# A change to a kernel

A Trainium2 kernel in raw Bass. Each change is traced through the code before it is run; then its result is given, and at the end why.

## The inputs

The reference program's inputs, by name, type and shape:

~~~text
x: float32 [8, 256, 256]
cond_1024: float32 [8, 256]
ctx_1024: float32 [8, 256, 256]
L0_xcond_q_mu: float32 [1, 1, 256]
L0_xcond_q_logsig: float32 [1, 1, 256]
L0_xcond_lnkv_g: float32 [256]
L0_xcond_lnkv_b: float32 [256]
L0_xcond_lnq_g: float32 [256]
L0_xcond_lnq_b: float32 [256]
L0_xcond_lnm_g: float32 [256]
L0_xcond_lnm_b: float32 [256]
L0_xcond_lnp_g: float32 [256]
L0_xcond_lnp_b: float32 [256]
L0_xcond_wk: float32 [256, 256]
L0_xcond_bk: float32 [256]
L0_xcond_wv: float32 [256, 256]
L0_xcond_bv: float32 [256]
L0_xcond_wq: float32 [256, 256]
L0_xcond_bq: float32 [256]
L0_xcond_wu: float32 [256, 256]
L0_xcond_bu: float32 [256]
L0_xcond_w1: float32 [256, 256]
L0_xcond_b1: float32 [256]
L0_xcond_w2: float32 [256, 256]
L0_xcond_b2: float32 [256]
L0_ffn_W_fc: float32 [1024, 256]
L0_ffn_ln_w: float32 [1024]
L0_ffn_ln_b: float32 [1024]
L0_ffn_W_proj: float32 [256, 1024]
~~~

## The kernel

This version passes the check below. Parts that the changes do not touch are left out, as marked.

~~~python
from contextlib import ExitStack
import concourse.bass as bass
from concourse import mybir
F32 = mybir.dt.float32
F16 = mybir.dt.float16
ALU = mybir.AluOpType
ACT = mybir.ActivationFunctionType
AX = mybir.AxisListType
B, N, K, D, H = 8, 256, 256, 256, 1024
ROUNDS = 3
P = 128
C2 = D // P
J2 = N // P
HT = H // P
HALF = 512
LOGIT_SCALE = float(D) ** 0.5
EPS_ATTN = 1e-8
LN_EPS = 1e-5
EPS_TERNARY = 1e-6
STEPS = 2 * B
LEAD = 6
CHUNK = 2 * H * D // P // (ROUNDS - 1) // B
RING = 2
COL = {name: C2 * i for i, name in enumerate(
    ["lnkv_g", "lnkv_b", "lnq_g", "lnm_g", "lnm_b", "bk", "bv", "b1"])}
COL_LNB = C2 * len(COL)
NCOL = COL_LNB + HT
ROW = {name: D * i for i, name in enumerate(["bu", "q_mu", "q_logsig", "lnp_g", "lnp_b", "b2"])}
ROWS_EARLY = 3 * D
ROW_LNW = D * len(ROW)
ROW_COND = ROW_LNW + H
NROW = ROW_COND + B * D
def build(nc, x, ctx_in, w_nat, w_tr, w_fc_t, w_proj_t, cols, rows, out):
    with ExitStack() as stack:
        def sb(name, shape, dt=F32):
            return stack.enter_context(nc.sbuf_tensor(name, [P] + shape, dt))
        def sem(name):
            return stack.enter_context(nc.semaphore(name))
        ps_t = [stack.enter_context(nc.psum_tensor(f"ps_t{i}", [P, HALF], F32)) for i in range(2)]
        ps_mid = [stack.enter_context(nc.psum_tensor(f"ps_mid{i}", [P, HALF], F32)) for i in range(2)]
        ps_low = [stack.enter_context(nc.psum_tensor(f"ps_low{i}", [P, 2, HALF], F32)) for i in range(2)]
        X = sb("X", [B, J2, D])
        S = sb("S", [B, J2, D])
        Y = sb("Y", [B, J2, D])
        XH = sb("XH", [B, J2, D])
        KT = sb("KT", [B, C2, N])
        V = sb("V", [B, J2, D + 2])
        XT = sb("XT", [2, C2, K])
        PR = sb("PR", [4, J2, K])
        GT = sb("GT", [4, C2, K])
# ... lines 51 to 78 left out
        cond_row = rowv[:, ROW_COND:].rearrange("p (b d) -> p b d", b=B)
        def row(name):
            return rowv[:, ROW[name]:ROW[name] + D]
        def col(name, c):
            return colv[:, COL[name] + c:COL[name] + c + 1]
        WK, WV, WU, W1, W2 = range(5)
        TK, TQ, TV = range(3)
# ... lines 86 to 89 left out
        GC = KT[:, :, :, :].rearrange("p b c n -> p (b c n)")[:, 2 * H:4 * H].rearrange("p (r h) -> p r h", r=2)
        XR = PR[:, 0:2]
        vf = V[:, :, :, :].rearrange("p b j d -> p (b j d)")
        def halves(at, n):
            return vf[:, at:at + n // 2].bitcast(F16)
# ... lines 95 to 120 left out
        rows_in = sem("rows_in")
        wkq_in = sem("wkq_in")
        wvu_in = sem("wvu_in")
        mlp_in = sem("mlp_in")
        ffn_in = sem("ffn_in")
        stored = sem("stored")
        consts = sem("consts")
        c_ready = sem("c_ready")
        w_prod = sem("w_prod")
        w_fold = sem("w_fold")
        cv_spread = sem("cv_spread")
        sig_ready = sem("sig_ready")
        xc_ready = sem("xc_ready")
        xq_ready = sem("xq_ready")
        xm_ready = sem("xm_ready")
        xf_ready = sem("xf_ready")
        x_scaled = sem("x_scaled")
        p_scaled = sem("p_scaled")
        y_ready = sem("y_ready")
        s_shifted = sem("s_shifted")
        t_ready = sem("t_ready")
        t_copied = sem("t_copied")
        mid_ready = sem("mid_ready")
        mid_read = sem("mid_read")
        low_ready = sem("low_ready")
        low_read = sem("low_read")
        max_ready = sem("max_ready")
        rinv_ready = sem("rinv_ready")
        attn_ready = sem("attn_ready")
        cinv_ready = sem("cinv_ready")
        mag_ready = sem("mag_ready")
        thr_ready = sem("thr_ready")
        below_ready = sem("below_ready")
        tern_ready = sem("tern_ready")
        lnb_parts = sem("lnb_parts")
        lnb_prod = sem("lnb_prod")
        lnb_copied = sem("lnb_copied")
        x1_ready = sem("x1_ready")
        x1_shifted = sem("x1_shifted")
        xth_ready = sem("xth_ready")
# ... lines 161 to 172 left out
        o_done = sem("o_done")
        dve_held, pool_held = sem("dve_held"), sem("pool_held")
        class Norm:
            def __init__(self, name, slots, used, per_item):
                self.slots = slots
                self.used, self.per_item = used, per_item
                self.st = sb(f"{name}_st", [slots, J2, 6])
                self.mv = sb(f"{name}_mv", [slots, J2, 2])
                self.ve = sb(f"{name}_ve", [slots, J2])
                self.nm = sb(f"{name}_nm", [slots, J2])
                self.ab = sb(f"{name}_ab", [slots, 2, J2])
                self.stats_done = sem(f"{name}_stats_done")
                self.moments = sem(f"{name}_moments")
                self.chain = sem(f"{name}_chain")
                self.coef = sem(f"{name}_coef")
        lnc, lnx = Norm("lnc", 2, xc_ready, 1), Norm("lnx", 2, y_ready, 2)
        lni, lnf = Norm("lni", 2, xq_ready, 1), Norm("lnf", 2, xf_ready, 2)
        lnq, lnm, lnp = (Norm(n, B, None, 0) for n in ("lnq", "lnm", "lnp"))
        x_v = x.rearrange("b (p j) d -> b p (j d)", j=J2)
        c_v = ctx_in.rearrange("b (p j) d -> b p (j d)", j=J2)
        o_v = out.rearrange("b (p j) d -> b p (j d)", j=J2)
        def flat(t, b):
            return t[:, b].rearrange("p j d -> p (j d)")
        def early(n):
            return isinstance(n, int) and n < 2
        def pairs(eng, step, start=0, lo=1, hi=B // 2 - 1):
            for b in range(start, 2 * lo):
                step(b, b % 2, b, None)
            with eng.Fori(lo, hi) as i:
                for u in range(2):
                    step(2 * i + u, u, None, None)
            for b in range(2 * hi, B):
                step(b, b % 2, None, b)
        def in_rounds(eng, step):
            for s in range(LEAD):
                step(0, s, False)
            with eng.Fori(0, ROUNDS - 1) as t:
                for s in range(LEAD, STEPS + LEAD):
                    step(t, s, False)
            for s in range(LEAD, STEPS + LEAD):
                step(ROUNDS - 1, s, True)
        def item(t, s, lag, last):
            i = s - lag
            if i < 0 or (last and i >= STEPS):
                return None
            return t + (i // STEPS), (i // B) % 2, i % B
        def ring(t, half, b):
            return t * STEPS + (B + half * B + b)
        T_FFN = B + ROUNDS * STEPS
        FFN_STEP = STEPS + 2
        Y_STEP = B + 4
        def bn_rows(dve, ln, at, tiles):
            dve.sem_inc(dve_held, 1)
            for j in range(J2):
                dve.bn_stats(ln.st[:, at, j], tiles[:, j]).then_inc(ln.stats_done, 1)
        def bn_sum(dve, ln, n, at):
            if ln.slots == 2 and not early(n):
                dve.wait_ge(ln.coef, n - 1)
            dve.wait_ge(ln.stats_done, J2 * n + J2)
            dve.sem_inc(dve_held, 1)
            for j in range(J2):
                dve.bn_aggr(ln.mv[:, at, j], ln.st[:, at, j]).then_inc(ln.moments, 1)
        def ln_coef(pool, ln, n, at, shift=True):
            if ln.slots == 2 and not early(n):
                pool.wait_ge(ln.used, (n - 1) * ln.per_item)
            pool.wait_ge(ln.moments, J2 * n + J2)
            pool.sem_inc(pool_held, 1)
            pool.tensor_scalar(ln.ve[:, at], ln.mv[:, at, :, 1], LN_EPS, None, ALU.add).then_inc(ln.chain, 1)
            if not shift:
                pool.wait_ge(ln.chain, n + 1)
                pool.tensor_tensor(ln.ab[:, at, 0], ln.ve[:, at], mhalf[:], ALU.pow).then_inc(ln.coef, 1)
                return
            pool.tensor_scalar(ln.nm[:, at], ln.mv[:, at, :, 0], -1.0, None, ALU.mult).then_inc(ln.chain, 1)
            pool.wait_ge(ln.chain, n * 3 + 2)
            pool.tensor_tensor(ln.ab[:, at, 0], ln.ve[:, at], mhalf[:], ALU.pow).then_inc(ln.chain, 1)
            pool.wait_ge(ln.chain, n * 3 + 3)
            pool.tensor_tensor(ln.ab[:, at, 1], ln.nm[:, at], ln.ab[:, at, 0], ALU.mult).then_inc(ln.coef, 1)
        def ln_apply(act, ln, n, at, src, dst, ready):
            act.wait_ge(ln.coef, n + 1)
            for j in range(J2):
                last = act.activation(dst[:, j], src[:, j], ACT.Identity,
                                      bias=ln.ab[:, at, 1, j:j + 1], scale=ln.ab[:, at, 0, j:j + 1])
            last.then_inc(ready, 1)
        def centre_gain(dve, ln, n, at, src, dst, gain, done):
            dve.wait_ge(ln.moments, J2 * n + J2)
            for j in range(J2):
                dve.scalar_tensor_tensor(out=dst[:, j], in0=src[:, j], scalar=ln.mv[:, at, j, 0:1], in1=gain,
                                         op0=ALU.subtract, op1=ALU.mult).then_inc(done, 1)
        def rstd_shift(dve, ln, n, at, src, dst, shift, done, ready):
            dve.wait_ge(ln.coef, n + 1)
            dve.wait_ge(done, J2 * n + J2)
            for j in range(J2):
                dve.scalar_tensor_tensor(out=dst[:, j], in0=src[:, j], scalar=ln.ab[:, at, 0, j:j + 1], in1=shift,
                                         op0=ALU.mult, op1=ALU.add).then_inc(ready, 1)
        def blocks_t(pe, dst, src):
            for c in range(C2):
                for j in range(J2):
                    last = pe.transpose(dst[:, c * K + j * P:c * K + (j + 1) * P],
                                        src[:, j, c * P:(c + 1) * P], ident[:])
            last.then_inc(t_ready, 1)
        def product(pe, dst, lhs_t, rhs, n=D):
            for m in range(2):
                for c in range(2):
                    last = pe.matmul(dst(m), lhs_t[:, c, m * P:(m + 1) * P], rhs[:, c, 0:n],
                                     start=(c == 0), stop=(c == 1))
            return last
        def side(ps):
            return lambda m: ps[:, m * D:(m + 1) * D]
        def copy_xt(act, s, u):
            act.wait_ge(t_ready, s + 1)
            act.wait_ge(mid_ready, s + 1)
            act.activation(XT[:, u].rearrange("p c k -> p (c k)"), ps_t[u][:], ACT.Copy).then_inc(t_copied, 1)
        FOLD_CK, FOLD_CV, FOLD_KQ, FOLD_K, FOLD_V, FOLD_ALL = 1, 2, 4, 8, 12, 15
        TERN_ALL = (ROUNDS - 1) * B
        block = stack.enter_context(nc.Block())
        @block.sync
        def _(sp):
            for b in range(B):
                for dst, src, s in ((S, c_v, ctx_in_sem[b % 2]), (X, x_v, x_in_sem[b % 2])):
                    if b >= 2:
                        sp.wait_ge(s, 16 * (b // 2))
                    sp.dma_start(flat(dst, b), src[b]).then_inc(s, 16)
            sp.dma_start(wn[:, W1:W2 + 1].rearrange("p w c d -> p w (c d)"),
                         w_nat[3:5].rearrange("w p n -> p w n")).then_inc(mlp_in, 16)
# ... lines 297 to 300 left out
            with sp.Fori(0, B) as b:
                sp.wait_ge(o_done, 2 * b + 2)
                sp.dma_start(o_v[b], flat(X, b)).then_inc(stored, 16)
            sp.wait_ge(stored, 16 * B)
        @block.gpsimd
        def _(pool):
# ... lines 307 to 309 left out
            pool.memset(V[:, :, :, D:D + 1], 1.0).then_inc(consts, 1)
            pool.wait_ge(consts, 1)
            pool.affine_select(out=ident[:], in_=ident[:], compare_op=ALU.not_equal, fill=1.0, base=0,
                               pattern=[[-1, P]], channel_multiplier=1).then_inc(consts, 1)
            pool.wait_ge(consts, 5)
            def prologue(b, u, first, last):
                if last is None:
                    ln_coef(pool, lnc, b + 2, u)
                if first is None or first >= 1:
                    ln_coef(pool, lni, b - 1, 1 - u)
                if last is None or last < B - 1:
                    ln_coef(pool, lnx, b + 1, 1 - u, shift=False)
            ln_coef(pool, lnc, 0, 0)
            ln_coef(pool, lnc, 1, 1)
            ln_coef(pool, lnx, 0, 0, shift=False)
            pairs(pool, prologue)
            ln_coef(pool, lni, B - 1, 1)
            def x1(b):
                pool.wait_ge(y_ready, ROUNDS * J2 * B + J2 * b + J2)
                pool.sem_inc(pool_held, 1)
                pool.tensor_tensor(flat(X, b), flat(X, b), flat(Y, b), ALU.add).then_inc(x1_ready, 1)
            def rstd_g(r, rt):
                if not early(r):
                    pool.wait_ge(o_done, r - 1)
                pool.wait_ge(sq_done, 2 * r + 2)
                pool.sem_inc(pool_held, 1)
                pool.tensor_scalar(grstd[:, rt, 0:1], qsum[:, rt, 0:1], qsum[:, rt, 1:2], H * LN_EPS,
                                   ALU.add, ALU.add).then_inc(g_chain, 1)
                pool.wait_ge(g_chain, 2 * r + 1)
                pool.tensor_tensor(grstd[:, rt, 1:2], grstd[:, rt, 0:1], mhalf[:, 0:1], ALU.pow).then_inc(g_chain, 1)
                pool.wait_ge(g_chain, 2 * r + 2)
                pool.sem_inc(pool_held, 1)
                pool.tensor_scalar(grstd[:, rt, 2:3], grstd[:, rt, 1:2], float(H) ** 0.5, None, ALU.mult)\
                    .then_inc(grstd_ready, 1)
            def ffn(b, u, rt, last=None):
                if rt == 0:
                    rstd_g(2 * b - 1, 1)
                else:
                    if last is None:
                        ln_coef(pool, lnf, b + 2, u, shift=False)
                    rstd_g(2 * b, 0)
                    pool.wait_ge(xf_ready, 2 * b + 2)
                    pool.sem_inc(pool_held, 1)
                    pool.tensor_tensor(flat(X, b), flat(X, b), lnb_out[:].rearrange("p j d -> p (j d)"),
                                       ALU.add).then_inc(x1_shifted, 1)
            def into_ffn(s):
                if 0 <= s - Y_STEP < B:
                    x1(s - Y_STEP)
                if s in (STEPS - 1, STEPS + 1):
                    k = (s - STEPS + 1) // 2
                    ln_coef(pool, lnf, k, k, shift=False)
                if s == FFN_STEP + 1:
                    pool.wait_ge(lnb_copied, 3)
                    ffn(0, 0, 1)
            def rounds(t, s, last):
                if s == 0:
                    pool.wait_ge(rows_in, 16)
                    for b in range(B):
                        pool.tensor_tensor(cond_row[:, b], cond_row[:, b], row("b2"), ALU.add).then_inc(c_ready, 1)
                    pool.wait_ge(c_ready, B)
                if it := item(t, s, 3, last):
                    r, half, b = it
                    if half == 0:
                        ln_coef(pool, lnm, r * B + b, b)
                    else:
                        ln_coef(pool, lnp, r * B + b, b, shift=False)
                if it := item(t, s, -3, last):
                    r, half, b = it
                    if half == 0 and s + 3 >= STEPS:
                        ln_coef(pool, lnq, (r - 1) * B + b, b)
                if it := item(t, s, 4, last):
                    r, half, b = it
                    if half == 0:
                        pool.wait_ge(xm_ready, r * B + (b + 1))
                        for j in range(J2):
                            pool.tensor_tensor(S[:, b, j], S[:, b, j], cond_row[:, b], ALU.add)\
                                .then_inc(s_shifted, 1)
                if last:
                    into_ffn(s)
            in_rounds(pool, rounds)
            def both(b, u, first, last):
                ffn(b, u, 0, last)
                ffn(b, u, 1, last)
            pairs(pool, both, start=1)
            rstd_g(2 * B - 1, 1)
        @block.scalar
        def _(act):
            def load(dst, src, s):
                act.dma_start(dst, src).then_inc(s, 16)
            load(wn[:, WK].rearrange("p c d -> p (c d)"), w_nat[0], wkq_in)
            load(colv[:], cols, cols_in)
            load(wt[:, TK:TQ + 1].rearrange("p w c d -> p w (c d)"), w_tr[0:2].rearrange("w p n -> p w n"), wkq_in)
            load(wn[:, WV:WU + 1].rearrange("p w c d -> p w (c d)"), w_nat[1:3].rearrange("w p n -> p w n"), wvu_in)
            load(wt[:, TV].rearrange("p c d -> p (c d)"), w_tr[2], wvu_in)
            load(rowv[:, 0:ROWS_EARLY], rows[0:ROWS_EARLY].rearrange("(a n) -> a n", a=1)
                 .broadcast_to([P, ROWS_EARLY]), bu_in)
            act.sem_inc(t_copied, RING)
            act.sem_inc(mid_read, 2 * RING)
            ln_apply(act, lnc, 0, 0, S[:, 0], XR[:, 0], xc_ready)
            act.wait_ge(bu_in, 16)
            act.activation(row("q_logsig"), row("q_logsig"), ACT.Exp).then_inc(sig_ready, 1)
            copy_xt(act, 0, 0)
            ln_apply(act, lnc, 1, 1, S[:, 1], XR[:, 1], xc_ready)
            def prologue(b, u, first, last):
                if last is None or last < B - 1:
                    copy_xt(act, b + 1, 1 - u)
                if last is None:
                    ln_apply(act, lnc, b + 2, u, S[:, b + 2], XR[:, u], xc_ready)
                act.wait_ge(w_fold, FOLD_K)
                act.wait_ge(mid_ready, b + (1 + RING))
                for c in range(C2):
                    act.activation(KT[:, b, c], ps_mid[u][:, c * N:(c + 1) * N], ACT.Identity,
                                   bias=kbias[:, c:c + 1], scale=kgain[:, c:c + 1]).then_inc(mid_read, 1)
                if first is None or first >= 1:
                    ln_apply(act, lni, b - 1, 1 - u, Y[:, b - 1], XH[:, b - 1], xq_ready)
            pairs(act, prologue)
            ln_apply(act, lni, B - 1, 1, Y[:, B - 1], XH[:, B - 1], xq_ready)
            def copy_high(b, u):
                act.wait_ge(t_ready, b + (T_FFN + 1))
                if not early(b):
                    act.wait_ge(f1_ready, 4 * b - 4)
                act.activation(XTh[:, u].rearrange("p c k -> p (c k)"), ps_t[0][:], ACT.Copy).then_inc(xth_ready, 1)
            def gelu_half(r, rt, h):
                act.wait_ge(f1_ready, 2 * r + (h + 1))
                if not early(r):
                    act.wait_ge(gc_done, 2 * r - 2)
                act.activation(Gf[:, rt, h * HALF:(h + 1) * HALF], ps_mid[h][:], ACT.Gelu,
                               accum_out=gsum[:, rt, h:h + 1]).then_inc(gelu_done, 1)
            def square_half(r, rt, h):
                act.wait_ge(gneg_ready, r + 1)
                if not early(r):
                    act.wait_ge(grstd_ready, r - 1)
                act.activation(flat(XH, 2 * rt + h), Gf[:, rt, h * HALF:(h + 1) * HALF], ACT.Square, bias=gneg[:, rt:rt + 1],
                               accum_out=qsum[:, rt, h:h + 1]).then_inc(sq_done, 1)
            def high_half(r, rt, h):
                act.wait_ge(tg_ready, 2 * r + (h + 1))
                if not early(r):
                    act.wait_ge(o_ready, r - 1)
                act.activation(GTh[:, rt, 4 * h:4 * h + 4].rearrange("p t k -> p (t k)"), ps_low[rt][:, h],
                               ACT.Copy).then_inc(gth_ready, 1)
            def ffn(b, u, rt, last=None):
                r = 2 * b + rt
                gelu_half(r, rt, 0)
                gelu_half(r, rt, 1)
                if not (isinstance(r, int) and r == 0):
                    high_half(r - 1, 1 - rt, 0)
                    high_half(r - 1, 1 - rt, 1)
                square_half(r, rt, 0)
                square_half(r, rt, 1)
                if rt == 0 and (last is None or last < B - 1):
                    copy_high(b + 1, 1 - u)
            def into_ffn(s):
                if s == STEPS:
                    copy_high(0, 0)
                if s in (FFN_STEP, FFN_STEP + 1):
                    ffn(0, 0, s - FFN_STEP)
            def rounds(t, s, last):
                if it := item(t, s, 0, last):
                    r, half, b = it
                    copy_xt(act, ring(r, half, b), b % 2)
                if s in (1, 2) and isinstance(t, int) and t == 0 and not last:
                    act.wait_ge(ffn_in, 32)
                    raw = wf[:, (s - 1) * C2 * H:s * C2 * H]
                    act.activation(w3[:, (s - 1) * C2 * H:s * C2 * H], raw, ACT.Abs,
                                   accum_out=absum[:, s - 1:s]).then_inc(mag_ready, 1)
                if it := item(t, s, -2, last):
                    r, half, b = it
                    if half == 0 and s + 2 >= STEPS:
                        ln_apply(act, lnq, (r - 1) * B + b, b, Y[:, b], XH[:, b], xq_ready)
                if it := item(t, s, 4, last):
                    r, half, b = it
                    if half == 0:
                        ln_apply(act, lnm, r * B + b, b, S[:, b], XH[:, b], xm_ready)
                if it := item(t, s, 1, last):
                    r, half, b = it
                    n = ring(r, half, b)
                    dst = PR if half == 0 else GT
                    if half == 0:
                        act.wait_ge(max_ready, r * B + (b + 1))
                    else:
                        act.wait_ge(mid_ready, n + (1 + RING))
                    if b >= 4:
                        act.wait_ge(low_ready, n - 4 + 1)
                    for j in range(2):
                        src = ps_mid[b % 2][:, j * K:(j + 1) * K]
                        if half == 0:
                            act.activation(dst[:, b % 4, j], src, ACT.Exp, bias=nmax[:, b, j:j + 1],
                                           accum_out=rsum[:, b, j:j + 1]).then_inc(mid_read, 1)
                        else:
                            act.activation(dst[:, b % 4, j], src, ACT.Gelu, bias=b1fold[:, j:j + 1])\
                               .then_inc(mid_read, 1)
                if last:
                    into_ffn(s)
            in_rounds(act, rounds)
            def both(b, u, first, last):
                ffn(b, u, 0, last)
                ffn(b, u, 1, last)
# ... lines 507 to 510 left out
        def _(dve):
            dve.sem_inc(low_read, 2 * RING)
            def rows_c(b, u):
                dve.wait_ge(ctx_in_sem[u], 8 * b + (16 - 8 * u))
                bn_rows(dve, lnc, u, S[:, b])
            def rows_x(b, u):
                dve.wait_ge(x_in_sem[u], 8 * b + (16 - 8 * u))
                bn_rows(dve, lnx, u, X[:, b])
            def rows_y(b, u):
                dve.wait_ge(y_ready, J2 * b + J2)
                bn_rows(dve, lni, u, Y[:, b])
            rows_c(0, 0)
# ... lines 523 to 525 left out
            dve.tensor_tensor(ckv[:, 0:2, 0], ps_low[0][:, 0, 0:2], colv[:, COL["bk"]:COL["bk"] + 2],
                              ALU.add).then_inc(w_fold, 1)
            rows_c(1, 1)
            rows_x(0, 0)
# ... lines 530 to 532 left out
            dve.tensor_tensor(ckv[:, 2:4, 0], ps_low[0][:, 1, 0:2], colv[:, COL["bv"]:COL["bv"] + 2],
                              ALU.add).then_inc(w_fold, 1)
            for c in range(C2):
                dve.tensor_scalar(Wkq[:, c], ps_mid[0][:, c * D:(c + 1) * D], col("lnkv_g", c), None,
                                  ALU.mult).then_inc(w_fold, 1)
            for c in range(C2):
                dve.tensor_scalar(kgain[:, c:c + 1], col("lnq_g", c), LOGIT_SCALE, None, ALU.mult).then_inc(w_fold, 1)
            dve.wait_ge(w_prod, 4)
            for c in range(C2):
                dve.tensor_scalar(kbias[:, c:c + 1], ps_low[1][:, 0, c:c + 1], col("lnq_g", c), LOGIT_SCALE,
                                  ALU.mult, ALU.mult).then_inc(w_fold, 1)
            dve.wait_ge(w_fold, FOLD_CV)
            dve.wait_ge(consts, 5)
            for c in range(C2):
                dve.tensor_scalar(bcol[:, c], ones[:], ckv[:, 2 + c], None, ALU.mult).then_inc(cv_spread, 1)
            dve.wait_ge(w_prod, 5)
            for c in range(C2):
                dve.tensor_scalar(Wvu[:, c], ps_mid[1][:, c * D:(c + 1) * D], col("lnkv_g", c), None,
                                  ALU.mult).then_inc(w_fold, 1)
            dve.wait_ge(bu_in, 16)
            dve.wait_ge(w_prod, 6)
            for j in range(J2):
                dve.tensor_tensor(vbias[:, j], ps_low[1][:, 1, 0:D], row("bu"), ALU.add).then_inc(w_fold, 1)
            dve.wait_ge(sig_ready, 1)
            def prologue(b, u, first, last):
# ... lines 558 to 567 left out
                if last is None or last < B - 1:
                    bn_sum(dve, lnx, b + 1, 1 - u)
                centre_gain(dve, lnx, b, u, X[:, b], XH[:, b], row("q_logsig"), x_scaled)
                dve.wait_ge(low_ready, b + 1)
                if isinstance(b, int) and b == 0:
                    dve.wait_ge(w_fold, FOLD_V)
                dve.tensor_tensor(V[:, b, :, 0:D], ps_low[u][:, 0].rearrange("p (j d) -> p j d", j=J2), vbias[:],
                                  ALU.add).then_inc(low_read, 2)
                rstd_shift(dve, lnx, b, u, XH[:, b], Y[:, b], row("q_mu"), x_scaled, y_ready)
            pairs(dve, prologue)
            rows_y(B - 1, 1)
            bn_sum(dve, lni, B - 1, 1)
            dve.wait_ge(mlp_in, 16)
            for c in range(C2):
                dve.tensor_scalar(W1g[:, c], wn[:, W1, c], col("lnm_g", c), None, ALU.mult).then_inc(w_fold, 1)
            dve.wait_ge(w_prod, 7)
            dve.tensor_tensor(b1fold[:], ps_low[0][:, 1, 0:2], colv[:, COL["b1"]:COL["b1"] + 2],
                              ALU.add).then_inc(w_fold, 1)
            dve.tensor_copy(lnbh[:], colv[:, COL_LNB:COL_LNB + HT]).then_inc(lnb_parts, 1)
            dve.wait_ge(lnb_parts, 1)
            dve.tensor_tensor(lnbl[:], colv[:, COL_LNB:COL_LNB + HT], lnbh[:], ALU.subtract).then_inc(lnb_parts, 1)
            def stats_f(b, u):
                dve.wait_ge(x1_ready, b + 1)
                bn_rows(dve, lnf, u, X[:, b])
                bn_sum(dve, lnf, b, u)
            def apply_f(b, u):
                dve.wait_ge(lnf.coef, b + 1)
                if not early(b):
                    dve.wait_ge(t_ready, b + (T_FFN - 1))
                for j in range(J2):
                    dve.tensor_scalar(XR[:, u, j], X[:, b, j], lnf.mv[:, u, j, 0:1], lnf.ab[:, u, 0, j:j + 1],
                                      ALU.subtract, ALU.mult).then_inc(xf_ready, 1)
            def low_parts(b, u):
                dve.wait_ge(xth_ready, b + 1)
                if not early(b):
                    dve.wait_ge(f1_ready, 4 * b - 4)
                dve.tensor_tensor(XTl[:, u].rearrange("p c k -> p (c k)"), ps_t[0][:],
                                  XTh[:, u].rearrange("p c k -> p (c k)"), ALU.subtract).then_inc(xtl_ready, 1)
            def centre(r, rt):
                dve.wait_ge(gelu_done, 2 * r + 2)
                if not early(r):
                    dve.wait_ge(sq_done, 2 * r - 2)
                dve.tensor_scalar(gneg[:, rt:rt + 1], gsum[:, rt, 0:1], gsum[:, rt, 1:2], -1.0 / H,
                                  ALU.add, ALU.mult).then_inc(gneg_ready, 1)
                if not early(r):
                    dve.wait_ge(tg_ready, 2 * r - 2)
                dve.wait_ge(gneg_ready, r + 1)
                for h in range(2):
                    dve.scalar_tensor_tensor(out=GC[:, rt, h * HALF:(h + 1) * HALF],
                                             in0=Gf[:, rt, h * HALF:(h + 1) * HALF], scalar=gneg[:, rt:rt + 1],
                                             in1=rowv[:, ROW_LNW + h * HALF:ROW_LNW + (h + 1) * HALF],
                                             op0=ALU.add, op1=ALU.mult).then_inc(gc_done, 1)
            def low_half(r, rt, h):
                dve.wait_ge(gth_ready, 2 * r + (h + 1))
                if not early(r):
                    dve.wait_ge(o_ready, r - 1)
                dve.tensor_tensor(GTl[:, rt, 4 * h:4 * h + 4].rearrange("p t k -> p (t k)"), ps_low[rt][:, h],
                                  GTh[:, rt, 4 * h:4 * h + 4].rearrange("p t k -> p (t k)"), ALU.subtract)\
                   .then_inc(gtl_ready, 1)
            def result(b, r, rt):
                dve.wait_ge(o_ready, r + 1)
                dve.wait_ge(grstd_ready, r + 1)
                dve.wait_ge(x1_shifted, b + 1)
                dve.scalar_tensor_tensor(out=X[:, b, rt], in0=ps_t[1][:, 0:D], scalar=grstd[:, rt, 2:3],
                                         in1=X[:, b, rt], op0=ALU.mult, op1=ALU.add).then_inc(o_done, 1)
            def ffn(b, u, rt, last=None):
                r = 2 * b + rt
                first = isinstance(b, int) and b == 0
                if rt == 0 and last is None:
                    stats_f(b + 2, u)
                centre(r, rt)
                if not first:
                    result(b - 1, r - 2, rt)
                if rt == 1 or not first:
                    low_half(r - 1, 1 - rt, 0)
                    low_half(r - 1, 1 - rt, 1)
                if rt == 0 and (last is None or last < B - 1):
                    low_parts(b + 1, 1 - u)
                if rt == 1 and last is None:
                    apply_f(b + 2, u)
            def into_ffn(s):
                if s == STEPS - 3:
                    dve.wait_ge(lnb_prod, 1)
                    dve.tensor_copy(lnb_row[0:1, :], ps_low[0][0:1, 1, 0:D]).then_inc(lnb_copied, 1)
                if s == STEPS - 2:
                    dve.wait_ge(lnb_prod, 2)
                    for j in range(J2):
                        dve.tensor_copy(lnb_out[:, j], ps_low[0][:, 1, D:2 * D]).then_inc(lnb_copied, 1)
                if s in (STEPS - 2, STEPS):
                    k = (s - STEPS + 2) // 2
                    stats_f(k, k)
                if s in (STEPS - 1, STEPS + 1):
                    k = (s - STEPS + 1) // 2
                    apply_f(k, k)
                if s == STEPS:
                    low_parts(0, 0)
                if s in (FFN_STEP, FFN_STEP + 1):
                    ffn(0, 0, s - FFN_STEP)
            def rounds(t, s, last):
                head = isinstance(t, int) and not last
                at_q = item(t, s, -3, last)
                at_q = at_q if at_q and at_q[1] == 0 and s + 3 >= STEPS else None
                if it := item(t, s, 2, last):
                    r, half, b = it
                    if half == 0:
                        dve.wait_ge(mid_read, ring(r, half, b) * 2 + (2 + 2 * RING))
                        dve.reciprocal(rinv[:, b], rsum[:, b]).then_inc(rinv_ready, 1)
                if it := item(t, s, 4, last):
                    r, half, b = it
                    if half == 1:
                        rstd_shift(dve, lnp, r * B + b, b, XH[:, b], Y[:, b], row("lnp_b"), p_scaled, y_ready)
                if it := item(t, s, 2, last):
                    r, half, b = it
                    if half == 0:
                        dve.wait_ge(rinv_ready, r * B + (b + 1))
                        for j in range(J2):
                            dve.tensor_scalar(PR[:, b % 4, j], PR[:, b % 4, j], rinv[:, b, j:j + 1], EPS_ATTN,
                                              ALU.mult, ALU.add).then_inc(attn_ready, 1)
                if at_q:
                    r, half, b = at_q
                    dve.wait_ge(y_ready, r * (J2 * B) + (J2 * b + J2))
                    bn_rows(dve, lnq, b, Y[:, b])
                if it := item(t, s, 1, last):
                    r, half, b = it
                    if half == 0:
                        dve.wait_ge(mid_ready, ring(r, half, b) + (1 + RING))
                        dve.tensor_reduce(nmax[:, b], ps_mid[b % 2][:].rearrange("p (j k) -> p j k", j=J2), AX.X,
                                          ALU.max, negate=True).then_inc(max_ready, 1)
                if at_q:
                    r, half, b = at_q
                    bn_sum(dve, lnq, (r - 1) * B + b, b)
                chunk = None
                if not head and not last and s % 2 == 0:
                    k = (s - LEAD) // 2
                    chunk = (t * B + k) * CHUNK
                    cut = bass.ds(chunk, CHUNK)
                if it := item(t, s, 3, last):
                    r, half, b = it
                    n = ring(r, half, b)
                    ps = ps_low[b % 2]
                    dve.wait_ge(low_ready, n + 1)
                    if half == 0:
                        dve.reciprocal(cinv[:, b], ps[:, :, D:D + 1]).then_inc(cinv_ready, 1)
                        if chunk is not None:
                            ternary_below(t * B + k, cut)
                        dve.wait_ge(cinv_ready, r * B + (b + 1))
                        for j in range(J2):
                            dve.scalar_tensor_tensor(out=S[:, b, j], in0=ps[:, j, 0:D], scalar=cinv[:, b, j],
                                                     in1=Y[:, b, j], op0=ALU.mult, op1=ALU.add).then_inc(low_read, 1)
                        ln = lnm
                    else:
                        dve.wait_ge(s_shifted, r * (J2 * B) + (J2 * b + J2))
                        dve.tensor_tensor(flat(S, b), ps[:, 0], flat(S, b), ALU.add).then_inc(low_read, 2)
                        if chunk is not None:
                            ternary_below(t * B + k, cut)
                        ln = lnp
                    dve.wait_ge(low_read, 2 * n + (2 + 2 * RING))
                    bn_rows(dve, ln, b, S[:, b])
                    if chunk is not None:
                        ternary_above(t * B + k, cut, (t * B + k))
                    bn_sum(dve, ln, r * B + b, b)
                    if half == 1:
                        centre_gain(dve, lnp, r * B + b, b, S[:, b], XH[:, b], row("lnp_g"), p_scaled)
                if head and s == LEAD - 1:
                    dve.tensor_scalar(thr[:, 0], ps_low[0][:, 1, D + 2:D + 4], 1.0 / (H * D), EPS_TERNARY,
                                      ALU.mult, ALU.add).then_inc(thr_ready, 1)
                    dve.wait_ge(thr_ready, 1)
                    dve.tensor_scalar(thr[:, 1], thr[:, 0], -0.5, None, ALU.mult).then_inc(thr_ready, 1)
                    dve.wait_ge(thr_ready, 2)
                    dve.tensor_scalar(thr[:, 0], thr[:, 1], -1.0, None, ALU.mult).then_inc(thr_ready, 1)
                    dve.wait_ge(thr_ready, 3)
                if last:
                    into_ffn(s)
            def ternary_below(n, cut):
                dve.tensor_scalar(below[:], wf[:, cut], thr_now(1, n), None, ALU.is_lt).then_inc(below_ready, 1)
            def ternary_above(n, cut, done):
                dve.wait_ge(below_ready, n + 1)
                dve.scalar_tensor_tensor(out=w3[:, cut], in0=wf[:, cut], scalar=thr_now(0, n), in1=below[:],
                                         op0=ALU.is_gt, op1=ALU.subtract).then_inc(tern_ready, 1)
            def thr_now(sign, n):
                return thr[:, sign, bass.ds(n_pass[0], 1)]
            n_pass = [None]
            def rounds_with_pass(t, s, last):
                n_pass[0] = t
                rounds(t, s, last)
            in_rounds(dve, rounds_with_pass)
            def both(b, u, first, last):
                ffn(b, u, 0, last)
                ffn(b, u, 1, last)
# ... lines 757 to 762 left out
        def _(pe):
            pe.sem_inc(mid_ready, RING)
            pe.wait_ge(wkq_in, 32)
            pe.wait_ge(cols_in, 16)
            def column(dst, w, v):
                for m in range(C2):
                    for c in range(C2):
                        last = pe.matmul(dst[:, m:m + 1], w[:, c, m * P:(m + 1) * P], v(c),
                                         start=(c == 0), stop=(c == C2 - 1))
                return last
# ... lines 773 to 784 left out
            def context_t(b, u):
                pe.wait_ge(xc_ready, b + 1)
                pe.wait_ge(t_copied, b + 1)
                blocks_t(pe, ps_t[u], XR[:, u])
            def keys_values(b, u):
                pe.wait_ge(t_copied, b + (1 + RING))
                if isinstance(b, int) and b == 0:
                    pe.wait_ge(w_fold, FOLD_V)
                pe.wait_ge(low_read, 2 * b + 2)
                product(pe, side(ps_low[u][:, 0]), XT[:, u], Wvu).then_inc(low_ready, 1)
                pe.wait_ge(mid_read, 2 * b + 2)
                product(pe, side(ps_mid[u]), Wkq, XT[:, u]).then_inc(mid_ready, 1)
            context_t(0, 0)
            def prologue(b, u, first, last):
                if last is None or last < B - 1:
                    context_t(b + 1, 1 - u)
                keys_values(b, u)
# ... lines 802 to 805 left out
            def rows_t(b, u):
                pe.wait_ge(xf_ready, 2 * b + 2)
                if isinstance(b, int) and b == 0:
                    pe.wait_ge(t_copied, T_FFN + RING)
                else:
                    pe.wait_ge(xtl_ready, b)
                blocks_t(pe, ps_t[0], XR[:, u])
            def fc(b, u, r, rt):
                if rt == 0:
                    pe.wait_ge(xtl_ready, b + 1)
                for h in range(2):
                    if isinstance(r, int) and r == 0:
                        pe.wait_ge(mid_read, 2 * T_FFN + 2 * RING)
                    else:
                        pe.wait_ge(gelu_done, 2 * r + (h - 1))
                    parts = [(c, part) for c in range(C2) for part in (XTh, XTl)]
# ... lines 822 to 838 left out
            def proj(r, rt):
                pe.wait_ge(gtl_ready, 2 * r + 2)
                if not (isinstance(r, int) and r == 0):
                    pe.wait_ge(o_done, r)
                for k in range(HT):
                    for part in (GTh, GTl):
                        last = pe.matmul(ps_t[1][:, 0:D], part[:, rt, k], WpT[:, k],
                                         start=(k == 0 and part is GTh), stop=(k == HT - 1 and part is GTl))
                last.then_inc(o_ready, 1)
            def ffn(b, u, rt, last=None):
                r = 2 * b + rt
                first = isinstance(b, int) and b == 0
                fc(b, u, r, rt)
                if rt == 1 or not first:
                    hidden_t(r - 1, 1 - rt)
                if rt == 0 and (last is None or last < B - 1):
                    rows_t(b + 1, 1 - u)
                if not first:
                    proj(r - 2, rt)
            def into_ffn(s):
                if s == STEPS - 4:
                    pe.wait_ge(tern_ready, TERN_ALL)
                    pe.wait_ge(lnb_parts, 2)
                    for k in range(HT):
                        for part in (lnbh, lnbl):
                            last = pe.matmul(ps_low[0][0:1, 1, 0:D], part[:, k:k + 1], WpT[:, k],
                                             start=(k == 0 and part is lnbh), stop=(k == HT - 1 and part is lnbl))
                    last.then_inc(lnb_prod, 1)
                if s == STEPS - 3:
                    pe.wait_ge(lnb_copied, 1)
                    pe.matmul(ps_low[0][:, 1, D:2 * D], ones[0:1, :], lnb_row[0:1, :], start=True, stop=True)\
                      .then_inc(lnb_prod, 1)
                if s == STEPS:
                    rows_t(0, 0)
                if s in (FFN_STEP, FFN_STEP + 1):
                    ffn(0, 0, s - FFN_STEP)
            def rounds(t, s, last):
                if it := item(t, s, 0, last):
                    r, half, b = it
                    if half == 0:
                        pe.wait_ge(xq_ready, r * B + (b + 1))
                    else:
                        pe.wait_ge(xm_ready, r * B + (b + 1))
                    pe.wait_ge(t_copied, ring(r, half, b) + 1)
                    blocks_t(pe, ps_t[b % 2], XH[:, b])
                if it := item(t, s, 1, last):
                    r, half, b = it
                    n = ring(r, half, b)
                    pe.wait_ge(t_copied, n + (1 + RING))
                    pe.wait_ge(mid_read, 2 * n + 2)
                    if half == 0:
                        product(pe, side(ps_mid[b % 2]), KT[:, b], XT[:, b % 2]).then_inc(mid_ready, 1)
                    else:
                        product(pe, side(ps_mid[b % 2]), W1g, XT[:, b % 2]).then_inc(mid_ready, 1)
                if it := item(t, s, 3, last):
                    r, half, b = it
                    n = ring(r, half, b)
                    ps = ps_low[b % 2]
                    if half == 0:
                        pe.wait_ge(attn_ready, r * (J2 * B) + (J2 * b + J2))
                        pe.wait_ge(low_read, 2 * n + 2)
                        if isinstance(t, int) and s == 3 and not last:
                            pe.wait_ge(w_fold, FOLD_ALL)
                        if isinstance(t, int) and s == LEAD - 1 and not last:
                            pe.wait_ge(mag_ready, 2)
                            pe.matmul(ps[:, 1, D + 2:D + 4], ones[:], absum[:], start=True, stop=True)
                        product(pe, lambda m: ps[:, m, 0:D + 1], PR[:, b % 4], V[:, b], D + 1).then_inc(low_ready, 1)
                    else:
                        pe.wait_ge(mid_read, 2 * n + (2 + 2 * RING))
                        pe.wait_ge(low_read, 2 * n + 2)
                        product(pe, side(ps[:, 0]), GT[:, b % 4], wn[:, W2]).then_inc(low_ready, 1)
                if last:
                    into_ffn(s)
            in_rounds(pe, rounds)
            def both(b, u, first, last):
                ffn(b, u, 0, last)
                ffn(b, u, 1, last)
# ... lines 916 to 919 left out
def kernel(**inputs):
# ... lines 921 to 925 left out
    def tiles(w):
        r, c = w.shape
        return w.reshape(r // P, P, c).transpose(1, 0, 2).reshape(P, -1)
    def columns(v):
        return v.reshape(-1, P).T
# ... lines 931 to 940 left out
    arrays = {k: np.ascontiguousarray(v) for k, v in arrays.items()}
    nc = bacc.Bacc("TRN2", target_bir_lowering=False, num_devices=1)
    aps = [nc.dram_tensor(k, v.shape, mybir.dt.from_np(v.dtype), kind="ExternalInput").ap() for k, v in arrays.items()]
    out = nc.dram_tensor("out", g["x"].shape, F32, kind="ExternalOutput").ap()
# ... lines 945 to 948 left out
~~~

## The check

Each version is built for the chip and then run in the instruction-level simulator with its race detector on. The run must end, and the outputs must be finite and agree with the reference within bounds. A version can fail by a data race, a semaphore race, a deadlock, NaN or inf, wrong values, a read of memory that it has not written, or a refusal by the build. The simulator fills memory that was never written with NaN and refuses most reads of bytes that still belong to an earlier tile.

## Change 1, to the kernel above

~~~diff
--- before.py
+++ after.py
@@ -135,8 +135,10 @@
         xm_ready = sem("xm_ready")
         xf_ready = sem("xf_ready")
         x_scaled = sem("x_scaled")
+        xp_ready = sem("xp_ready")
         p_scaled = sem("p_scaled")
         y_ready = sem("y_ready")
+        x_shifted = sem("x_shifted")
         s_shifted = sem("s_shifted")
         t_ready = sem("t_ready")
         t_copied = sem("t_copied")
@@ -219,8 +221,7 @@
         def ring(t, half, b):
             return t * STEPS + (B + half * B + b)
         T_FFN = B + ROUNDS * STEPS
-        FFN_STEP = STEPS + 2
-        Y_STEP = B + 4
+        FFN_STEP = STEPS + 1
         def bn_rows(dve, ln, at, tiles):
             dve.sem_inc(dve_held, 1)
             for j in range(J2):
@@ -324,10 +325,6 @@
             ln_coef(pool, lnx, 0, 0, shift=False)
             pairs(pool, prologue)
             ln_coef(pool, lni, B - 1, 1)
-            def x1(b):
-                pool.wait_ge(y_ready, ROUNDS * J2 * B + J2 * b + J2)
-                pool.sem_inc(pool_held, 1)
-                pool.tensor_tensor(flat(X, b), flat(X, b), flat(Y, b), ALU.add).then_inc(x1_ready, 1)
             def rstd_g(r, rt):
                 if not early(r):
                     pool.wait_ge(o_done, r - 1)
@@ -353,10 +350,8 @@
                     pool.tensor_tensor(flat(X, b), flat(X, b), lnb_out[:].rearrange("p j d -> p (j d)"),
                                        ALU.add).then_inc(x1_shifted, 1)
             def into_ffn(s):
-                if 0 <= s - Y_STEP < B:
-                    x1(s - Y_STEP)
-                if s in (STEPS - 1, STEPS + 1):
-                    k = (s - STEPS + 1) // 2
+                if s in (STEPS - 2, STEPS):
+                    k = (s - STEPS + 2) // 2
                     ln_coef(pool, lnf, k, k, shift=False)
                 if s == FFN_STEP + 1:
                     pool.wait_ge(lnb_copied, 3)
@@ -367,16 +362,15 @@
                     for b in range(B):
                         pool.tensor_tensor(cond_row[:, b], cond_row[:, b], row("b2"), ALU.add).then_inc(c_ready, 1)
                     pool.wait_ge(c_ready, B)
-                if it := item(t, s, 3, last):
-                    r, half, b = it
-                    if half == 0:
-                        ln_coef(pool, lnm, r * B + b, b)
-                    else:
-                        ln_coef(pool, lnp, r * B + b, b, shift=False)
+                if last:
+                    into_ffn(s)
                 if it := item(t, s, -3, last):
                     r, half, b = it
                     if half == 0 and s + 3 >= STEPS:
                         ln_coef(pool, lnq, (r - 1) * B + b, b)
+                if it := item(t, s, 3, last):
+                    r, half, b = it
+                    ln_coef(pool, lnp if half else lnm, r * B + b, b)
                 if it := item(t, s, 4, last):
                     r, half, b = it
                     if half == 0:
@@ -384,8 +378,21 @@
                         for j in range(J2):
                             pool.tensor_tensor(S[:, b, j], S[:, b, j], cond_row[:, b], ALU.add)\
                                 .then_inc(s_shifted, 1)
-                if last:
-                    into_ffn(s)
+                        if last:
+                            for j in range(J2):
+                                pool.tensor_tensor(X[:, b, j], X[:, b, j], row("lnp_b"), ALU.add)\
+                                    .then_inc(x_shifted, 1)
+                    else:
+                        pool.wait_ge(p_scaled, r * (J2 * B) + (J2 * b + J2))
+                        if last:
+                            pool.wait_ge(x_shifted, J2 * b + J2)
+                            for j in range(J2):
+                                pool.tensor_tensor(X[:, b, j], X[:, b, j], XH[:, b, j], ALU.add)\
+                                    .then_inc(x1_ready, 1)
+                        else:
+                            for j in range(J2):
+                                pool.tensor_tensor(Y[:, b, j], XH[:, b, j], row("lnp_b"), ALU.add)\
+                                    .then_inc(y_ready, 1)
             in_rounds(pool, rounds)
             def both(b, u, first, last):
                 ffn(b, u, 0, last)
@@ -480,6 +487,8 @@
                     r, half, b = it
                     if half == 0:
                         ln_apply(act, lnm, r * B + b, b, S[:, b], XH[:, b], xm_ready)
+                    else:
+                        ln_apply(act, lnp, r * B + b, b, S[:, b], XH[:, b], xp_ready)
                 if it := item(t, s, 1, last):
                     r, half, b = it
                     n = ring(r, half, b)
@@ -587,7 +596,7 @@
             dve.wait_ge(lnb_parts, 1)
             dve.tensor_tensor(lnbl[:], colv[:, COL_LNB:COL_LNB + HT], lnbh[:], ALU.subtract).then_inc(lnb_parts, 1)
             def stats_f(b, u):
-                dve.wait_ge(x1_ready, b + 1)
+                dve.wait_ge(x1_ready, J2 * b + J2)
                 bn_rows(dve, lnf, u, X[:, b])
                 bn_sum(dve, lnf, b, u)
             def apply_f(b, u):
@@ -646,18 +655,18 @@
                 if rt == 1 and last is None:
                     apply_f(b + 2, u)
             def into_ffn(s):
-                if s == STEPS - 3:
+                if s == STEPS - 4:
                     dve.wait_ge(lnb_prod, 1)
                     dve.tensor_copy(lnb_row[0:1, :], ps_low[0][0:1, 1, 0:D]).then_inc(lnb_copied, 1)
                 if s == STEPS - 2:
                     dve.wait_ge(lnb_prod, 2)
                     for j in range(J2):
                         dve.tensor_copy(lnb_out[:, j], ps_low[0][:, 1, D:2 * D]).then_inc(lnb_copied, 1)
+                if s in (STEPS - 3, STEPS - 1):
+                    k = (s - STEPS + 3) // 2
+                    stats_f(k, k)
                 if s in (STEPS - 2, STEPS):
                     k = (s - STEPS + 2) // 2
-                    stats_f(k, k)
-                if s in (STEPS - 1, STEPS + 1):
-                    k = (s - STEPS + 1) // 2
                     apply_f(k, k)
                 if s == STEPS:
                     low_parts(0, 0)
@@ -672,10 +681,6 @@
                     if half == 0:
                         dve.wait_ge(mid_read, ring(r, half, b) * 2 + (2 + 2 * RING))
                         dve.reciprocal(rinv[:, b], rsum[:, b]).then_inc(rinv_ready, 1)
-                if it := item(t, s, 4, last):
-                    r, half, b = it
-                    if half == 1:
-                        rstd_shift(dve, lnp, r * B + b, b, XH[:, b], Y[:, b], row("lnp_b"), p_scaled, y_ready)
                 if it := item(t, s, 2, last):
                     r, half, b = it
                     if half == 0:
@@ -683,6 +688,13 @@
                         for j in range(J2):
                             dve.tensor_scalar(PR[:, b % 4, j], PR[:, b % 4, j], rinv[:, b, j:j + 1], EPS_ATTN,
                                               ALU.mult, ALU.add).then_inc(attn_ready, 1)
+                if it := item(t, s, 4, last):
+                    r, half, b = it
+                    if half == 1:
+                        dve.wait_ge(xp_ready, r * B + (b + 1))
+                        for j in range(J2):
+                            dve.tensor_tensor(XH[:, b, j], XH[:, b, j], row("lnp_g"), ALU.mult)\
+                               .then_inc(p_scaled, 1)
                 if at_q:
                     r, half, b = at_q
                     dve.wait_ge(y_ready, r * (J2 * B) + (J2 * b + J2))
@@ -726,8 +738,6 @@
                     if chunk is not None:
                         ternary_above(t * B + k, cut, (t * B + k))
                     bn_sum(dve, ln, r * B + b, b)
-                    if half == 1:
-                        centre_gain(dve, lnp, r * B + b, b, S[:, b], XH[:, b], row("lnp_g"), p_scaled)
                 if head and s == LEAD - 1:
                     dve.tensor_scalar(thr[:, 0], ps_low[0][:, 1, D + 2:D + 4], 1.0 / (H * D), EPS_TERNARY,
                                       ALU.mult, ALU.add).then_inc(thr_ready, 1)
@@ -868,7 +878,7 @@
                     pe.wait_ge(lnb_copied, 1)
                     pe.matmul(ps_low[0][:, 1, D:2 * D], ones[0:1, :], lnb_row[0:1, :], start=True, stop=True)\
                       .then_inc(lnb_prod, 1)
-                if s == STEPS:
+                if s == STEPS - 1:
                     rows_t(0, 0)
                 if s in (FFN_STEP, FFN_STEP + 1):
                     ffn(0, 0, s - FFN_STEP)
~~~

### Trace

1. Hunks in order.
- Semaphores `xp_ready` and `x_shifted` are added.
- `FFN_STEP` goes from 18 to 17, and `Y_STEP` goes.
- Pool `x1` (X += Y, one `x1_ready` per item) is removed.
- Pool `into_ffn`: `lnf` coefficients move to s = 14 and 16, and the `x1` call goes.
- Pool `rounds`: `into_ffn` moves first, and `lnp` coefficients now include the shift.
- Pool lag 4 gains X += lnp_b (`x_shifted`), X += XH (`x1_ready`) and Y = XH + lnp_b (`y_ready`).
- Act lag 4, half 1: `ln_apply(lnp)` from S into XH (`xp_ready`).
- DVE `stats_f` waits for `J2 * b + J2`.
- DVE `into_ffn`: the `lnb_row` copy moves to s = 12, `stats_f` to 13 and 15, `apply_f` to 14 and 16.
- DVE lag 4, half 1: `rstd_shift` is replaced by XH *= lnp_g (`p_scaled`). `centre_gain` on `lnp` is removed.
- PE: `rows_t(0, 0)` moves to s = 15.

2. Does the new `lnp` chain close within a step? Pool at lag 3 makes `lnp.coef`. Act at lag 4 waits `act.wait_ge(ln.coef, n + 1)`, writes XH and increments `xp_ready` once per item. DVE waits `r * B + (b + 1)`, multiplies both tiles and gives `p_scaled` two. Pool waits `r * (J2 * B) + (J2 * b + J2)`. For r=0, b=0 the values are 1 and 2; for r=1, b=3 they are 12 and 24; for r=2, b=7 they are 24 and 48. The coefficient comes one step earlier, so there is no cycle.

3. Is the chain count in `ln_coef` right with the shift on? Each item increments `ln.chain` three times, and the waits are `n * 3 + 2` and `n * 3 + 3`. `lnp` is now always called in this form, so the counts are exact. `lnp_ab` has `[slots, 2, J2]`, and index 1 is written before `lnp.coef` rises.

4. Can act overwrite XH while PE still transposes it? PE reads XH[b] for half 1 at lag 0. The coefficient that act waits for depends on statistics of S, taken after `dve.wait_ge(low_ready, n + 1)` for the same item, whose PE product follows that transpose. That orders it. The next writer of XH is `ln_apply(lnq)`, whose statistics wait for `y_ready`, raised by the Pool instruction that reads XH. Closed.

5. `y_ready` now has a second incrementing engine. DVE gives 16 in the prologue, and Pool gives 2 per item for rounds 0 and 1. Pool's first increment follows `p_scaled`, which DVE issues after its whole prologue. The `lnq` wait `r * (J2 * B) + (J2 * b + J2)` with r=1, b=0 is 18, exactly Pool's first two. Round 2 gives none, and no `lnq` item exists after it. Closed.

6. Who writes `x_shifted`? The only increment is in Pool lag 4, half 0, under `if last:`. Which steps reach it? `in_rounds` runs s = 0..5 with t=0, then the loop over t = 0, 1 with s = 6..21, all with `last` False, then s = 6..21 with t=2 and `last` True.

In the last section, `item(2, s, 4, True)` gives i = s − 4. The first step, s=6, gives i=2, hence b=2. Steps 6..11 give b = 2, 3, 4, 5, 6, 7. Then i = 8 starts half 1.

Where are round 2's items b=0 and b=1 of half 0? In the loop at t=1, s=20: i=16, r = 1 + 1 = 2, half 0, b=0. At s=21: b=1. There `last` is False, so the X addition is skipped. The total is six items times `J2` = 12 increments.

7. Which waits need it? `pool.wait_ge(x_shifted, J2 * b + J2)` for half 1 of the last section, s = 12..19:
- b=0 (s=12) needs 2, b=1 needs 4, b=2 needs 6; 12 have been issued, so these are met.
- b=5 (s=17) needs 12: met exactly.
- b=6 (s=18) needs 14: the semaphore stops at 12.

Could another increment arrive? The name is new and appears in no other hunk. Pool's later steps have no half-0 item at lag 4, and Pool itself is the one waiting. The wait never ends.

8. Is the Pool instruction stream able to arrive there? At s=14, `ln_coef(lnf, 0)` needs `stats_f(0)` of DVE s=13, which needs `x1_ready` 2 from Pool s=12. At s=16, `lnf` 1 needs `x1_ready` 4 from Pool s=13. At s=18, `ffn(0, 0, 1)` runs first: `ln_coef(lnf, 2)` needs `x1_ready` 6 (Pool s=14) and `xf_ready` 2; `rstd_g(0, 0)` needs `sq_done` 2 from act s=17. All are earlier work. Pool therefore reaches the wait for 14.

9. Does the gap have a data effect as well? X[0] and X[1] never get `lnp_b`, so items 0 and 1 are wrong by that row. Their additions still run, because waits of 2 and 4 are met by items 2 and 3. The output comparison comes only after the run has ended.

10. Does an earlier race appear in the moved FFN start? `rows_t(0, 0)` at s=15 waits `xf_ready` 2 and `t_copied` 56 + 2, every round copy. `apply_f(0)` writes PR slot 0 at s=14; its last PE reader is b=4 of half 0 at s=7, before the `low_ready` DVE has waited for. `fc` at s=17 waits for `mid_read` 2·56 + 4, all reads through act's s=16. `square_half` for r=1 writes XH[2] and XH[3], read by Pool at s = 14 and 15. Pool's later `lnf` 1 coefficient at s=16 is waited for by DVE's `apply_f(1)`, ahead of the `gneg_ready` that act needs. Pool's cores each work in order, and the Trainium skill's GPSIMD reference says that completion needs all eight. Closed.

11. The `lnb_row` copy now sits at DVE s=12, behind `lnb_prod` 1 from PE s=12. PE's wait on `tern_ready` 16 concerns earlier loop work. PE's next use at s=13 waits `lnb_copied` 1. Bank 1 of `ps_low[0]` is not used by half 1, which writes `ps[:, 0]`. Hidden parts of `fc` and `hidden_t` do not affect the count in step 7.

12. Weighing: the `x_shifted` shortfall is certain on every schedule, 12 against 14. The missing bias on items 0 and 1 is also certain but shows only in a finished run. The forecast is a Pool engine stopped at s=18 of the last round, with DVE, PE, act and the output stores following, so a hang.

Verdict before the run: it deadlocks (chance of passing: 2 in 100).

### Result

The version deadlocked.

~~~text
DeadlockException: Deadlock detected!
simulate(): machine quiescent with 9 timeline(s) still parked — deadlock:
  The program has branches, so an instruction said to be still to come may never run.
  Core 0: PL is stuck at I-950 (TensorTensor, kernel.py:390): x_shifted (Sem126) is 12 and must be >= 14. Everything found on this core that adds to it has run; PL I-839 (TensorTensor, kernel.py:383) is the last in program order.
  Core 0: PE is stuck at I-4982 (EventSemaphore, just before kernel.py:271): xf_ready (Sem121) is 6 and must be >= 8. DVE I-3508 (TensorScalarPtr, kernel.py:607) would add 1, but comes 7 instructions after I-3498, where DVE is stuck; 5 more instructions would add to it.
  Core 0: DVE is stuck at I-3498 (EventSemaphore, just before kernel.py:640): grstd_ready (Sem154) is 1 and must be >= 2. PL I-963 (TensorScalarPtr, kernel.py:339) would add 1, but comes 9 instructions after I-950, where PL is stuck; 10 more instructions would add to it.
  Core 0: SP is stuck at I-5429 (FusedRegOps, just before kernel.py:304): o_done (Sem160) is 1 and must be >= 2. DVE I-3499 (TensorScalarPtr, kernel.py:640) would add 1, but comes 1 instruction after I-3498, where DVE is stuck; 10 more instructions would add to it.
  Core 0: ACT is stuck at I-1819 (Activation, kernel.py:449): grstd_ready (Sem154) is 1 and
~~~

## Trying a fix

Steps 6 and 7 found it: PL waits at I-950 for `x_shifted` 14 at item 6, and six last-section items left it at 12. The repair owes items 0 and 1 their additions exactly once. Adding them at the first last-section item, b = `LEAD - 4`, keeps item order and the looped code unchanged.

~~~diff
--- before.py
+++ after.py
@@ -380,7 +380,8 @@
                                 .then_inc(s_shifted, 1)
                         if last:
-                            for j in range(J2):
-                                pool.tensor_tensor(X[:, b, j], X[:, b, j], row("lnp_b"), ALU.add)\
-                                    .then_inc(x_shifted, 1)
+                            for k in range(0 if b == LEAD - 4 else b, b + 1):
+                                for j in range(J2):
+                                    pool.tensor_tensor(X[:, k, j], X[:, k, j], row("lnp_b"), ALU.add)\
+                                        .then_inc(x_shifted, 1)
                     else:
                         pool.wait_ge(p_scaled, r * (J2 * B) + (J2 * b + J2))
~~~

At s=6 Pool now shifts items 0, 1 and 2, then one item a step, so `x_shifted` reaches 16 and meets the waits for 14 and 16. X is not read between the prologue and these additions, and Pool has since waited for later DVE work. The bias gap of step 9 closes too. The remaining risk is a fault in the later FFN items, which the stall hid, through buffers named in left-out lines. Chance of passing: 85 in 100.

The patched version passed the check.

The run confirms that `x_shifted` now covers all eight items and that no fault behind the stall fails the check; the patched version was not run on a chip. The patch cures the fault: X[0] and X[1] receive `lnp_b`, and no wait is loosened or added. It gives up no part of the change, only the even spread, since Pool does three items' additions at s=6.

## Why change 1 failed

The rule is that a wait ends only if increments enough to meet it come from work that does not stand behind it; that only 12 increments can come ahead of the wait for 14 follows from the code's arithmetic, and the runs agree. Before the change `x1` was indexed by `s - Y_STEP`, whose eight items all fall in the final section. A chip would hang too, since no instruction supplies the missing increments; the Trainium skill's page on debugging hangs names unsatisfiable semaphore waits as a cause. A chip was not run.

The trace in hindsight. The forecast was right. Steps 6 and 7 decided it and hold. Step 8's claim that Pool gets past `ffn(0, 0, 1)` is settled by the message, in which Pool stands at I-950. Step 4 is wrong on one point: after act, the next writer of XH is DVE's multiply by `row("lnp_g")`, which `xp_ready` orders; `ln_apply(lnq)` comes after that. Step 9's second fault, X[0] and X[1] without `lnp_b`, is real by the code; its effect on values was not seen, since the failing run did not end. Steps 10 and 11 touch partly left-out `fc` and `hidden_t`, but the finding does not rest on them.

To carry over. When per-item work is put under a `last` flag in a software-pipelined schedule, list the items that the final section really holds at that lag: items that already ran at the end of the previous loop trip, with the flag False, are skipped. Compare the increments that do not stand behind each wait with the count that it needs.
